# A change to a kernel

A Trainium2 kernel in raw Bass. Each change is traced through the code before it is run; then its result is given, and at the end why.

## The inputs

From the reference program:

~~~python
kernel_name = 'mk_decoder_postln_d2_seqx_r8_03e50f'
~~~

The reference program's inputs, by name, type and shape:

~~~text
x: float32 [128, 64, 128]
ctx_1024: float32 [128, 64, 128]
mask_Bx1xS2_if1: int32 [128, 1, 64]
L0_attn_Wq: float32 [128, 128]
L0_attn_Wk: float32 [128, 128]
L0_attn_Wv: float32 [256, 128]
L0_attn_Wg: float32 [256, 128]
L0_attn_Wgk1: float32 [32, 128]
L0_attn_Wgk2: float32 [128, 32]
L0_attn_bgk2: float32 [128]
L0_attn_Wout: float32 [128, 256]
L0_attn_rms_w: float32 [64]
L0_xattn_Wq: float32 [128, 128]
L0_xattn_bq: float32 [128]
L0_xattn_Wk: float32 [128, 128]
L0_xattn_bk: float32 [128]
L0_xattn_Wo: float32 [128, 128]
L0_xattn_bo: float32 [128]
L0_ffn_w_gate: float32 [512, 128]
L0_ffn_w_up: float32 [512, 128]
L0_ffn_w_down: float32 [128, 512]
L1_attn_W_attn: float32 [128, 384]
L1_attn_b_attn: float32 [384]
L1_attn_W_proj: float32 [128, 128]
L1_attn_b_proj: float32 [128]
L1_attn_temperature: float32 [1]
L1_xattn_Wq: float32 [128, 128]
L1_xattn_Wk: float32 [128, 128]
L1_xattn_Wv: float32 [128, 128]
L1_xattn_Wo: float32 [128, 128]
L1_ffn_base_w: float32 [128, 128]
L1_ffn_base_b: float32 [128]
L1_ffn_lora_A: float32 [128, 8]
L1_ffn_lora_B: float32 [8, 8, 128]
L1_ffn_router_w: float32 [8, 128]
L1_ffn_router_b: float32 [8]
~~~

## The kernel

This version passes the check below. Parts that the changes do not touch are left out, as marked.

~~~python
from contextlib import ExitStack
import numpy as np
import concourse.bass as bass
from concourse import mybir
SUBLAYERS = 6
NSEQ, SEQ, D = 128, 64, 128
P = 128
TILE = 2 * SEQ
NT = NSEQ * SEQ // TILE
G = 4
NG = NT // G
GW = G * TILE
H, HD = 16, 8
OH = H // 2
QH = H // 4
GH, GDK, GDV = 4, 32, 64
LEVELS = 6
HALF = SEQ // 2
# ... lines 19 to 21 left out
E, R = 8, 8
LN_EPS = 1e-5
# ... lines 24 to 33 left out
X = mybir.AxisListType.X
# ... lines 35 to 57 left out
    rows = np.zeros((P, 2, 32), np.float32)
# ... lines 59 to 84 left out
def back(g, p, t, k):
    groups, t = (t - k) // G, (t - k) % G
    g, p = g + groups, (p + groups) % 2
    if isinstance(g, int) and not 0 <= g < NG:
        return None
    return g, p, t
def drive(eng, early, halves, lag, peel=2):
    if not isinstance(halves, tuple):
        halves = (halves,)
    for part in range(G * len(halves)):
        early(0, 0, part)
    def group(g, p, last=False):
# ... lines 97 to 116 left out
    def new(self, *names):
        for n in names:
            self.sems[n] = self.nc.alloc_semaphore(name=f"{self.tag}_{n}")
# ... lines 120 to 126 left out
    def await_nth(self, eng, name, g, n, per):
        eng.wait_ge(self.sems[name], g * per + n)
# ... lines 129 to 131 left out
    def free_group(self, eng, name, g, per, turn=2):
        if not (isinstance(g, int) and g < turn):
            eng.wait_ge(self.sems[name], (g - turn) * per + per)
    def free_last(self, eng, name, g, t, k):
        if isinstance(g, int) and g * G + t < k:
            return
        eng.wait_ge(self.sems[name], g * G + (t + 1 - k))
# ... lines 139 to 144 left out
def tokens(sh, g, t=0, n=G):
    return sh.xs[:, bass.ds(g * GW + t * TILE, n * TILE)]
def vector_norm_tile(nc, eng, sh, b, c, g, p, t, out_ps):
    c.await_tile(eng, "out_done", g, t)
    if t == 0:
        c.free_group(eng, "norm", g, 1, turn=2)
    nc.vector.tensor_tensor(b.h[:, p, t, :], out_ps[:, t * D:(t + 1) * D], tokens(sh, g, t, 1), ALU.add) \
        .then_inc(c["h"], 1)
    vector_stats(nc, eng, b, c, g, p, t)
# ... lines 154 to 159 left out
    c.await_tile(eng, "stats", g, G - 1)
    nc.vector.tensor_tensor(b.dm[:, :], st[:, :, 1], st[:, :, 4], ALU.subtract).then_inc(c["moments"], 1)
    nc.vector.tensor_tensor(b.sm[:, :], st[:, :, 1], st[:, :, 4], ALU.add).then_inc(c["moments"], 1)
    nc.vector.tensor_tensor(b.sv[:, :], st[:, :, 2], st[:, :, 5], ALU.add).then_inc(c["moments"], 1)
    c.await_nth(eng, "moments", g, 3, 7)
    nc.vector.tensor_tensor(b.dm2[:, :], b.dm[:, :], b.dm[:, :], ALU.mult).then_inc(c["moments"], 1)
    nc.vector.tensor_scalar(b.mean[:, p, :], b.sm[:, :], 0.5, None, ALU.mult).then_inc(c["moments"], 1)
# ... lines 167 to 172 left out
def scalar_norm_group(nc, eng, sh, b, c, g, p):
    c.await_nth(eng, "moments", g, 7, 7)
    nc.scalar.activation(b.lnv[:, p, :], b.ve[:, p, :], ACT.Ln).then_inc(c["lnv"], 1)
    c.await_nth(eng, "lnv", g, 1, 1)
    c.free_group(eng, "newton", g, 4)
    nc.scalar.activation(b.rs0[:, p, :], b.lnv[:, p, :], ACT.Exp, scale=-0.5).then_inc(c["rs0"], 1)
# ... lines 179 to 190 left out
        last = nc.vector.tensor_scalar(tokens(sh, g, t, 1), b.h[:, p, t, :], b.mean[:, p, t:t + 1],
                                       b.rstd[:, p, t:t + 1], ALU.subtract, ALU.mult)
    last.then_inc(c["norm"], 1)
def pool_fetch(nc, eng, sh, b, c, g, p, bias=None):
    c.free_group(eng, "xT_done", g, 1)
    nc.gpsimd.tensor_copy(b.xg[:, p, :], tokens(sh, g)).then_inc(c["xg"], 1)
    if bias is not None:
        x = tokens(sh, g).rearrange("q (t d) -> q t d", d=D)
        nc.gpsimd.tensor_tensor(x, x, bias.unsqueeze(1).to_broadcast([P, G, D]), ALU.add) \
            .then_inc(c["xr"], 1)
def tensor_xT(nc, eng, sh, b, c, g, p, bank):
    c.await_nth(eng, "xg", g, 1, 1)
    for t in range(G):
        last = nc.tensor.transpose(bank[:, t * TILE:(t + 1) * TILE],
                                   b.xg[:, p, t * D:(t + 1) * D], sh.ident[:, :])
    last.then_inc(c["xT_done"], 1)
def scalar_xT(nc, eng, b, c, g, p, bank):
    c.await_nth(eng, "xT_done", g, 1, 1)
    nc.scalar.activation(b.xT[:, p, :], bank[:, :], ACT.Copy).then_inc(c["xT"], 1)
def common_buffers(sb, b):
    b.xg = sb("xg", [P, 2, GW], F32)
    b.xT = sb("xT", [P, 2, GW], F32)
    b.h = sb("h", [P, 2, G, D], F32)
    b.stats = sb("stats", [P, 2, G, 6], F32)
    b.mean = sb("mean", [P, 2, G], F32)
    b.ve = sb("ve", [P, 2, G], F32)
    b.dm, b.sm, b.sv, b.dm2, b.vn = (sb(n, [P, G], F32) for n in ("dm", "sm", "sv", "dm2", "vn"))
    b.rstd = sb("rstd", [P, 2, G], F32)
# ... lines 219 to 223 left out
COMMON_SEMS = ("xg", "xr", "xT_done", "xT", "out_done", "h", "stats", "moments", "lnv", "rs0", "newton", "norm")
def norm_buffers(sb, b):
    b.h = sb("h", [P, 2, G, D], F32)
    b.stats = sb("stats", [P, 2, G, 6], F32)
    b.dm, b.sm, b.sv, b.dm2, b.v1, b.v2, b.vv, b.shift = (
        sb(n, [P, G], F32) for n in ("dm", "sm", "sv", "dm2", "v1", "v2", "vv", "shift"))
    b.rstd = sb("rstd", [P, 2, G], F32)
    b.nshift = sb("nshift", [P, 2, G], F32)
# ... lines 232 to 234 left out
    c.await_tile(eng, "out_done", g, t)
    c.free_tile(eng, "norm", g, t)
# ... lines 237 to 244 left out
    c.await_tile(eng, "stats", g, G - 1)
    nc.gpsimd.tensor_tensor(b.dm[:, :], st[:, :, 1], st[:, :, 4], ALU.subtract).then_inc(c["rstd"], 1)
    nc.gpsimd.tensor_tensor(b.sm[:, :], st[:, :, 1], st[:, :, 4], ALU.add).then_inc(c["rstd"], 1)
    nc.gpsimd.tensor_tensor(b.sv[:, :], st[:, :, 2], st[:, :, 5], ALU.add).then_inc(c["rstd"], 1)
    c.await_nth(eng, "rstd", g, 3, NORM_OPS)
    nc.gpsimd.tensor_tensor(b.dm2[:, :], b.dm[:, :], b.dm[:, :], ALU.mult).then_inc(c["rstd"], 1)
    nc.gpsimd.tensor_scalar(b.v1[:, :], b.sv[:, :], 1.0 / D, LN_EPS, ALU.mult, ALU.add).then_inc(c["rstd"], 1)
    c.await_nth(eng, "rstd", g, 4, NORM_OPS)
    hold(eng, c)
    nc.gpsimd.tensor_scalar(b.v2[:, :], b.dm2[:, :], half / 2.0 / D, 1.0, ALU.mult, ALU.mult).then_inc(c["rstd"], 1)
    c.await_nth(eng, "rstd", g, 6, NORM_OPS)
    nc.gpsimd.tensor_tensor(b.vv[:, :], b.v1[:, :], b.v2[:, :], ALU.add).then_inc(c["rstd"], 1)
    c.await_nth(eng, "rstd", g, 7, NORM_OPS)
    c.free_group(eng, "norm", g, G)
    nc.gpsimd.tensor_tensor(b.rstd[:, p, :], b.vv[:, :], sh.neg_half[:, :], ALU.pow).then_inc(c["rstd"], 1)
    c.await_nth(eng, "rstd", g, 8, NORM_OPS)
    nc.gpsimd.tensor_tensor(b.shift[:, :], b.sm[:, :], b.rstd[:, p, :], ALU.mult).then_inc(c["rstd"], 1)
    c.await_nth(eng, "rstd", g, 9, NORM_OPS)
    hold(eng, c)
    nc.gpsimd.tensor_scalar(b.nshift[:, p, :], b.shift[:, :], -0.5, 1.0, ALU.mult, ALU.mult).then_inc(c["rstd"], 1)
# ... lines 265 to 270 left out
def tensor_scores(nc, S, still, spread, start=True, stop=True):
# ... lines 272 to 284 left out
    pp = t % 2
    c.await_tile(eng, "scores", g, t)
    m = mx[:, pp, :].rearrange("q (r j) -> q r j", j=QH)
    nc.vector.tensor_reduce(m, quads(S), X, ALU.max).then_inc(c["mx"], 1)
    c.await_tile(eng, "mx", g, t)
# ... lines 290 to 292 left out
def attention_over_keys(nc, sh, kind, a):
    causal = kind == "causal"
    masked = kind == "masked"
    with ExitStack() as ctx:
        b = Shared()
        def sb(name, shape, dt=F32):
            return ctx.enter_context(nc.sbuf_tensor(f"{kind}_{name}", shape, dt))
        def bank(name, n=1):
            return ctx.enter_context(nc.psum_tensor(f"{kind}_{name}", [P, n * 512], F32))
        norm_buffers(sb, b)
        b.xg = sb("xg", [P, 2, GW])
        b.xT = sb("xT", [P, 2, GW])
# ... lines 305 to 311 left out
        mx = sb("mx", [P, 2, H])
# ... lines 313 to 320 left out
            ones = sb("ones", [P, P])
# ... lines 322 to 331 left out
        S = bank("S", 4)
        T, E_ = bank("T"), bank("E")
        OB = [bank("O0"), bank("O1")]
# ... lines 335 to 339 left out
        loads = [(wq[:, :], a["wq"]), (wk[:, :], a["wk"]), (wo[:, :], a["wo"]), (wv[:, :], a["wv"]),
                 (heads[:, :], sh.dram["quad_heads"]), (sum_rows[:, :, :], sh.dram["sum_rows"])]
# ... lines 342 to 349 left out
        NW = 16 * len(loads)
# ... lines 351 to 391 left out
            def slot(g, p, t):
                if (n := back(g, p, t, 3)) and n[2] == G - 1:
                    pool_moments(nc, pool, sh, b, c, n[0], n[1])
# ... lines 395 to 413 left out
            def turn_x(g, p):
                if causal:
                    c.free_group(pe, "v", g, 2, turn=1)
                else:
                    c.await_nth(pe, "kT", g, 1, 1)
                c.await_nth(pe, "xg", g, 1, 1)
                for t in range(G):
                    last = nc.tensor.transpose(E_[:, t * TILE:(t + 1) * TILE], b.xg[:, p, t * D:(t + 1) * D],
                                               sh.ident[:, :])
                last.then_inc(c["xT_done"], 1)
# ... lines 424 to 570 left out
                nc.vector.tensor_scalar(bv_all[:, :], ones[:, :], bv[:, 0:1], None, ALU.mult).then_inc(c["prep"], 1)
                nc.vector.reciprocal(qscale[:, :], temp[:, :]).then_inc(c["prep"], 1)
                nc.vector.tensor_copy(bias_left[:, :], bias_left_f[:, :]).then_inc(c["prep"], 1)
                nc.vector.tensor_copy(bias_right[:, :], bias_right_f[:, :]).then_inc(c["prep"], 1)
                dve.wait_ge(c["prep"], 4)
                nc.vector.tensor_scalar(bq[:, :], bq[:, :], qscale[:, 0:1], None, ALU.mult).then_inc(c["prep"], 1)
# ... lines 577 to 581 left out
                nc.vector.tensor_copy(mask_f[:, :], mask_i[:, :]).then_inc(c["prep"], 1)
# ... lines 583 to 594 left out
            def slot(g, p, t):
                if n := back(g, p, t, 3):
                    weighted(*n)
                if n := back(g, p, t, 0):
                    vector_softmax_in(nc, dve, c, S, mx, pe_in, n[0], n[2])
                if n := back(g, p, t, 3):
                    gg, p2, tt = n
                    if tt == 0:
                        c.await_nth(dve, "xr" if causal else "xg", gg, 1, 1)
                    vector_residual(nc, dve, sh, b, c, gg, p2, tt, OB[tt % 2][:, 2 * P:2 * P + D])
            drive(dve, lambda g, p, part: None, (lambda g, p, t: None, slot), 3, peel=4)
def attention_over_queries(nc, sh, a):
    with ExitStack() as ctx:
        b = Shared()
        def sb(name, shape, dt=F32):
            return ctx.enter_context(nc.sbuf_tensor(f"cross_{name}", shape, dt))
        def bank(name, n=1):
            return ctx.enter_context(nc.psum_tensor(f"cross_{name}", [P, n * 512], F32))
        norm_buffers(sb, b)
        b.xg = sb("xg", [P, 2, GW])
        b.xT = sb("xT", [P, 2, GW])
# ... lines 616 to 624 left out
        mx = sb("mx", [P, 2, H])
# ... lines 626 to 628 left out
        sums, rinv = sb("sums", [P, 2, H]), sb("rinv", [P, 2, H])
        oT = sb("oT", [P, 2, 2, SEQ])
        S = bank("S", 4)
        E_ = bank("E")
        OB = bank("O", 2)
        OUT = bank("OUT")
# ... lines 635 to 639 left out
        loads = [(wq[:, :], a["wq"]), (wk[:, :], a["wk"]), (wo[:, :], a["wo"]),
                 (heads[:, :], sh.dram["quad_heads"]),
                 (bq[:, :], a["bq"].rearrange("(n a) -> n a", a=1)), (bk[:, :], a["bk"].rearrange("(n a) -> n a", a=1)),
                 (bo[:, :], a["bo"].rearrange("(a n) -> a n", a=1).to_broadcast([P, D]))]
        NW = 16 * len(loads)
# ... lines 645 to 797 left out
            nc.vector.tensor_scalar(bq[:, :], bq[:, :], qscale[:, 0:1], None, ALU.mult).then_inc(c["prep"], 1)
# ... lines 799 to 804 left out
                c.await_tile(dve, "sums", g, t)
# ... lines 806 to 814 left out
            def slot(g, p, t):
                if n := back(g, p, t, 0):
                    vector_softmax_in(nc, dve, c, S, mx, pe_in, n[0], n[2])
                if n := back(g, p, t, 3):
                    gg, p2, tt = n
                    if tt == 0:
                        c.await_nth(dve, "xr", gg, 1, 1)
                    vector_residual(nc, dve, sh, b, c, gg, p2, tt, OUT[:, tt * D:(tt + 1) * D])
                if n := back(g, p, t, 1):
                    scale_values(*n)
# ... lines 825 to 830 left out
def gated_linear_attention(nc, sh, a):
    with ExitStack() as ctx:
        b = Shared()
        def sb(name, shape, dt=F32):
            return ctx.enter_context(nc.sbuf_tensor(f"gla_{name}", shape, dt))
        def bank(name, n=1):
            return ctx.enter_context(nc.psum_tensor(f"gla_{name}", [P, n * 512], F32))
        VW = GH * GDV
        b.xg, b.xT = sb("xg", [P, 2, GW]), sb("xT", [P, 2, GW])
# ... lines 840 to 872 left out
        OB, OUT = bank("OB"), bank("OUT")
# ... lines 874 to 880 left out
        UP, FINE, LOW, AT, R = LEVELS - 2, 2, LEVELS - 1, LEVELS, 5
# ... lines 882 to 991 left out
        def _(pe):
# ... lines 993 to 998 left out
            def turn_x(g, p):
                c.await_nth(pe, "xg", g, 1, 1)
                if g >= 1:
                    c.await_nth(pe, "ex", g - 1, G, G)
                for t in range(G):
                    last = nc.tensor.transpose(EA[:, t * TILE:(t + 1) * TILE],
                                               b.xg[:, p, t * D:(t + 1) * D], sh.ident[:, :])
                last.then_inc(c["xT_done"], 1)
# ... lines 1007 to 1023 left out
            def decay_sums(g, p, t):
                for s_ in range(2):
                    rows = slice(s_ * SEQ, (s_ + 1) * SEQ)
# ... lines 1027 to 1029 left out
            def gram(g, p, i):
                free_back(pe, "at", g, i, AT, 1)
                for level in range(LEVELS):
# ... lines 1033 to 1038 left out
                    for t in range(2):
                        for s_ in range(2):
                            for h in range(GH):
                                rows = slice(h * GDK, (h + 1) * GDK)
# ... lines 1043 to 1053 left out
            def mix(g, p, i):
                await_pair(pe, "at", g, i, AT, AT)
                free_back(pe, "o", g, i, 1, 1)
                for t in range(2):
                    for h in range(GH):
                        for s_ in range(2):
                            rows = slice(s_ * SEQ, (s_ + 1) * SEQ)
# ... lines 1061 to 1064 left out
            def turn(g, i, bank_):
# ... lines 1066 to 1136 left out
        def _(act):
# ... lines 1138 to 1141 left out
            def inputs(g, p):
                c.await_nth(act, "xT_done", g, 1, 1)
                c.free_group(act, "vg_done", g, G)
                nc.scalar.activation(b.xT[:, p, :], EA[:, :], ACT.Copy).then_inc(c["xT"], 1)
# ... lines 1146 to 1167 left out
            def gates(g, p):
                c.await_nth(act, "vg", g, G, G)
                c.free_group(act, "yg", g, 2)
                nc.scalar.activation(gate[:, p, :, :], vg[:, p, :, VW:], ACT.Silu).then_inc(c["gate"], 1)
                nc.scalar.preload_act_table_set("natural_log_exp_and_others")
# ... lines 1173 to 1181 left out
            def cross(g, i):
                await_pair(act, "gram", g, i, 1, 1)
                free_back(act, "o_done", g, i, 1, 2)
                for s_ in range(2):
                    rows = slice(s_ * SEQ, s_ * SEQ + HALF)
# ... lines 1187 to 1189 left out
            def outputs(g, p, i):
                await_pair(act, "o_done", g, i, 1, 1)
                if i == 0:
                    c.free_group(act, "y", g, 2)
                nc.scalar.activation(o[:, p, 2 * i:2 * i + 2, :], OB[:, :].rearrange("q (t n) -> q t n", n=VW), ACT.Copy) \
                    .then_inc(c["o"], 1)
# ... lines 1196 to 1200 left out
            def turned(g, i, bank_):
                await_pair(act, "yT_done", g, i, 1, 1)
                free_pair(act, "out_done", g, i, 1, 1)
                nc.scalar.activation(yT[:, i, :, :], bank_[:, :].rearrange("q (t n) -> q t n", n=VW), ACT.Copy) \
                    .then_inc(c["yT"], 1)
            def normalise(g, p, t):
                c.await_nth(act, "rstd", g, 4, 4)
                nc.scalar.activation(tokens(sh, g, t, 1), b.h[:, p, t, :], ACT.Identity,
                                     bias=b.nshift[:, p, t:t + 1], scale=b.rstd[:, p, t:t + 1]).then_inc(c["norm"], 1)
# ... lines 1210 to 1255 left out
        def _(dve):
# ... lines 1257 to 1292 left out
            def place(g, p, i):
# ... lines 1294 to 1306 left out
                base = (LEVELS - 2) * HALF
# ... lines 1308 to 1324 left out
            def refine_roots(g):
# ... lines 1326 to 1331 left out
                c.await_nth(dve, "r", g, 4, R)
                c.free_group(dve, "y", g, 2, turn=1)
                nc.vector.tensor_tensor(rs[:, :], r3[:, :], r0[:, :], ALU.mult).then_inc(c["r"], 1)
            def scaled(g, p, i):
                c.await_nth(dve, "r", g, R, R)
# ... lines 1337 to 1342 left out
            def residual(g, p, i):
                if i == 0:
                    c.free_group(dve, "norm", g, G)
                await_pair(dve, "out_done", g, i, 1, 1)
# ... lines 1347 to 1350 left out
                for t in (2 * i, 2 * i + 1):
                    nc.vector.bn_stats(b.stats[:, p, t, :], b.h[:, p, t, :]).then_inc(c["stats"], 1)
            def moments(g, p):
                c.await_nth(dve, "stats", g, G, G)
                c.free_group(dve, "rstd", g, 4)
                for t in range(G):
                    nc.vector.bn_aggr(b.mv[:, p, t, :], b.stats[:, p, t, :]).then_inc(c["moments"], 1)
# ... lines 1358 to 1384 left out
def quantised_ffn(nc, sh, a):
    with ExitStack() as ctx:
        b = Shared()
        def sb(name, shape, dt=F32):
            return ctx.enter_context(nc.sbuf_tensor(f"ffn_{name}", shape, dt))
        def bank(name, dt=F32):
            return ctx.enter_context(nc.psum_tensor(f"ffn_{name}", [P, 512 if dt == F32 else 1024], dt))
# ... lines 1392 to 1395 left out
        neg_half = sb("neg_half", [P, G])
# ... lines 1397 to 1402 left out
        ones = sb("ones", [P, P])
        ident = sb("ident", [P, P], F16)
# ... lines 1405 to 1407 left out
        xp, xr = sb("xp", [P, 2, GW]), sb("xr", [P, 2, GW])
# ... lines 1409 to 1414 left out
        XT, HT = bank("XT", F16), bank("HT", F16)
        OUT = [bank("OUT0"), bank("OUT1")]
# ... lines 1417 to 1422 left out
        loads = [(w[0][:, :], a["w_gate_T"]), (w[1][:, :], a["w_up_T"]),
                 (w[2][:, :].rearrange("q (n d) -> q n d", n=NCH), a["w_down_T"].rearrange("(n q) d -> q n d", q=P))]
        NW = 16 * len(loads)
# ... lines 1426 to 1428 left out
        def _(sp):
            for dst, src in loads:
                sp.dma_start(dst, src).then_inc(c["weights"], 16)
            sp.wait_ge(c["weights"], NW)
        @block.gpsimd
        def _(pool):
            nc.gpsimd.memset(ones[:, :], 1.0).then_inc(c["ones"], 1)
            nc.gpsimd.memset(back_off[:, :], -HALF_OFFSET).then_inc(c["ones"], 1)
            nc.gpsimd.memset(neg_half[:, :], -0.5).then_inc(c["ones"], 1)
            pool.wait_ge(c["ones"], 3)
            pool.wait_ge(c["prep"], 1)
            def early(g, p, part):
                if part == 0:
# ... lines 1442 to 1455 left out
                    nc.gpsimd.tensor_scalar(xr[:, p, :], xp[:, p, :], 1.0, ROUND_HALF, ALU.mult, ALU.add) \
                        .then_inc(c["xr"], 1)
# ... lines 1458 to 1466 left out
            def quantise_inner(g, p, t):
# ... lines 1468 to 1470 left out
                nc.gpsimd.tensor_scalar(hr[:, t % 2, :], hh[:, t % 2, :], hs[:, p, t:t + 1], ROUND_HALF,
                                        ALU.mult, ALU.add).then_inc(c["hr"], 1)
# ... lines 1473 to 1477 left out
            def norm_scales(g, p):
                c.await_nth(pool, "moments", g, G, G)
# ... lines 1480 to 1484 left out
                nc.gpsimd.tensor_tensor(b.rstd[:, p, :], b.ve[:, p, :], neg_half[:, :], ALU.pow).then_inc(c["rstd"], 1)
# ... lines 1486 to 1492 left out
            def slot(g, p, t):
                if n := back(g, p, t, 1):
                    quantise_inner(*n)
                if (n := back(g, p, t, 3)) and n[2] == G - 1:
                    norm_scales(n[0], n[1])
            drive(pool, early, slot, 3, peel=4)
        @block.tensor
        def _(pe):
            pe.wait_ge(c["ones"], 3)
            pe.wait_ge(c["wabs"], 3)
            nc.tensor.matmul(WS[:, 0:3], ones[:, :], wabs[:, :], start=True, stop=True).then_inc(c["wsum"], 1)
            pe.wait_ge(c["prep"], 1)
            def early(g, p, part):
                if part == 2:
                    c.await_nth(pe, "xr", g, 1, 1)
                    c.free_group(pe, "xqT", g, 1, turn=1)
                    for t in range(G):
                        last = nc.tensor.transpose(XT[:, t * P:(t + 1) * P],
                                                   low_half(xr[:, p, t * D:(t + 1) * D]), ident[:, :])
                    last.then_inc(c["xqT_done"], 1)
            def slot(g, p, t):
                if n := back(g, p, t, 0):
                    gg, pp, tt = n
# ... lines 1516 to 1520 left out
                if n := back(g, p, t, 2):
# ... lines 1522 to 1533 left out
                    last.then_inc(c["out_done"], 1)
            drive(pe, early, slot, 2, peel=4)
        @block.scalar
        def _(act):
            nc.scalar.preload_act_table_set("silu_and_others")
            act.wait_ge(c["ones"], 3)
            def early(g, p, part):
                if part == 2:
                    c.await_nth(act, "xqT_done", g, 1, 1)
                    c.free_group(act, "gu", g, 2 * G)
                    nc.scalar.activation(xqT[:, p, :], XT[:, 0:GW], ACT.Identity, bias=back_off[:, 0:1]) \
                        .then_inc(c["xqT"], 1)
            def normalise(g, p):
                c.await_nth(act, "rstd", g, 4, 4)
                for t in range(G):
                    last = nc.scalar.activation(tokens(sh, g, t, 1), b.h[:, p, t, :], ACT.Identity,
                                                bias=b.nshift[:, p, t:t + 1], scale=b.rstd[:, p, t:t + 1])
                last.then_inc(c["norm"], 1)
            def slot(g, p, t):
                if n := back(g, p, t, 0):
                    gg, pp, tt = n
# ... lines 1555 to 1558 left out
                    nc.scalar.activation(sg[:, tt % 2, :], GB[tt % 2][:, :], ACT.Silu,
                                         scale=gs[:, pp, tt:tt + 1]).then_inc(c["sg"], 1)
# ... lines 1561 to 1570 left out
        def _(dve):
            dve.wait_ge(c["weights"], NW)
# ... lines 1573 to 1575 left out
            nc.vector.tensor_copy(ident[:, :], sh.ident[:, :]).then_inc(c["wprep"], 1)
# ... lines 1577 to 1580 left out
            nc.vector.reciprocal(wscale[:, :], wmean[:, :]).then_inc(c["wprep"], 1)
# ... lines 1582 to 1585 left out
            for i in range(3):
                nc.vector.tensor_scalar(wr[i][:, :], w[i][:, :], wscale[:, i:i + 1], ROUND, ALU.mult, ALU.add) \
# ... lines 1588 to 1593 left out
            for i in range(3):
                last = nc.vector.tensor_scalar(wi[i][:, :], w[i][:, :], ROUND, None, ALU.subtract)
            last.then_inc(c["prep"], 1)
            def early(g, p, part):
# ... lines 1598 to 1602 left out
                nc.vector.tensor_reduce(am0[:, p, :], tokens(sh, g).rearrange("q (t d) -> q t d", d=D), X, ALU.max,
# ... lines 1604 to 1608 left out
                nc.vector.reciprocal(xs_[:, p, :], am[:, p, :]).then_inc(c["xscale"], 1)
            def gate_up(g, p, t):
                c.await_tile(dve, "sg", g, t)
                c.await_nth(dve, "gu", 2 * g, 2 * t + 2, G)
                c.free_last(dve, "hr", g, t, 2)
                nc.vector.tensor_tensor(hh[:, t % 2, :], UB[t % 2][:, :], sg[:, t % 2, :], ALU.mult) \
                    .then_inc(c["hh"], 1)
            def largest(g, p, t):
                c.await_tile(dve, "hh", g, t)
                nc.vector.tensor_reduce(hm[:, p, t:t + 1], hh[:, t % 2, :], X, ALU.max, apply_absolute_value=True) \
                    .then_inc(c["hm"], 1)
            def scale_inner(g, p, t):
                s = slice(t, t + 1)
# ... lines 1622 to 1628 left out
                nc.vector.reciprocal(hs[:, p, s], h3[:, p, s]).then_inc(c["hscale"], 1)
            def residual(g, p, t):
                c.await_tile(dve, "out_done", g, t)
                c.await_tile(dve, "ho", g, t)
                if t == 0:
                    c.free_group(dve, "norm", g, 1)
                nc.vector.scalar_tensor_tensor(b.h[:, p, t, :], OUT[t % 2][:, t * D:(t + 1) * D],
                                               ho[:, p, t:t + 1], tokens(sh, g, t, 1), ALU.mult, ALU.add) \
                    .then_inc(c["h"], 1)
            def stats(g, p, t):
                c.await_tile(dve, "h", g, t)
                nc.vector.bn_stats(b.stats[:, p, t, :], b.h[:, p, t, :]).then_inc(c["stats"], 1)
            def moments(g, p):
                c.await_tile(dve, "stats", g, G - 1)
                c.free_group(dve, "rstd", g, 4)
                hold(dve, c)
                for t in range(G):
                    nc.vector.bn_aggr(b.mv[:, p, t, :], b.stats[:, p, t, :]).then_inc(c["moments"], 1)
            def slot(g, p, t):
                cur, out = back(g, p, t, 1), back(g, p, t, 3)
                if cur:
                    gate_up(*cur)
                if out:
                    residual(*out)
                if cur:
                    largest(*cur)
                if out:
                    stats(*out)
                if cur:
                    scale_inner(*cur)
                if out and out[2] == G - 1:
                    moments(out[0], out[1])
            drive(dve, early, slot, 3, peel=4)
def lora_mixture(nc, sh, a):
    with ExitStack() as ctx:
# ... lines 1664 to 1691 stand in the diff
                sp.dma_start(dst, src).then_inc(c["weights"], 16)
# ... lines 1693 to 1796 stand in the diff
    quantised_ffn(nc, sh, {k[7:]: v for k, v in d.items() if k.startswith("L0_ffn_")})
def run_mixture(nc, sh, d):
    lora_mixture(nc, sh, {k[7:]: v for k, v in d.items() if k.startswith("L1_ffn_")})
def decoder(nc, d, out, sublayers=SUBLAYERS):
    sh = Shared()
    sh.dram = d
    with ExitStack() as ctx:
        sh.xs = ctx.enter_context(nc.sbuf_tensor("xs", [P, NT * D], F32))
        sh.ident = ctx.enter_context(nc.sbuf_tensor("ident_sb", [P, P], F32))
        sh.neg_half = ctx.enter_context(nc.sbuf_tensor("neg_half", [P, G], F32))
        x_in = d["x"].rearrange("(t s) k d -> (s k) t d", s=2)
        x_out = out.rearrange("(t s) k d -> (s k) t d", s=2)
        with ExitStack() as c1:
            loaded = c1.enter_context(nc.semaphore("loaded"))
            block = c1.enter_context(nc.Block())
            @block.sync
            def _(sp):
                for n in range(8):
                    sp.dma_start(sh.xs[:, n * 8 * D:(n + 1) * 8 * D].rearrange("q (t d) -> q t d", d=D),
                                 x_in[:, n * 8:(n + 1) * 8, :]).then_inc(loaded, 16)
                sp.dma_start(sh.ident[:, :], d["ident"]).then_inc(loaded, 16)
                sp.wait_ge(loaded, 9 * 16)
            @block.gpsimd
            def _(pool):
                nc.gpsimd.memset(sh.neg_half[:, :], -0.5)
        for n in SEQUENCE[:sublayers]:
            n(nc, sh, d)
        with ExitStack() as c1:
            stored = c1.enter_context(nc.semaphore("stored"))
            block = c1.enter_context(nc.Block())
            @block.sync
            def _(sp):
                for n in range(8):
                    sp.dma_start(x_out[:, n * 8:(n + 1) * 8, :],
# ... lines 1831 to 1837 left out
def run_causal(nc, sh, d):
    w, bias = d["L1_attn_W_attn"], d["L1_attn_b_attn"]
    attention_over_keys(nc, sh, "causal", dict(
        wq=w[:, 0:D], wk=w[:, D:2 * D], wv=d["L1_attn_Wv_parity"], wo=d["L1_attn_W_proj"],
        bq=bias[0:D], bk=bias[D:2 * D], bv=bias[2 * D:3 * D], bo=d["L1_attn_b_proj"],
# ... lines 1843 to 1851 left out
def lay_out(inputs):
    a = {k: np.asarray(v) for k, v in inputs.items()}
    ctx = a.pop("ctx_1024")
    a["ctx_T"] = ctx.reshape(NSEQ * SEQ, D).T
# ... lines 1856 to 1867 left out
def kernel(**inputs):
# ... lines 1869 to 1880 left out
~~~

## The check

Each version is built for the chip and then run in the instruction-level simulator with its race detector on. The run must end, and the outputs must be finite and agree with the reference within bounds. A version can fail by a data race, a semaphore race, a deadlock, NaN or inf, wrong values, a read of memory that it has not written, or a refusal by the build. The simulator fills memory that was never written with NaN and refuses most reads of bytes that still belong to an earlier tile. The race detector takes semaphore waits and drains, with what follows from them, as order. Queue order serves between TensorE's matmuls and transposes, except in the row-tile case below; on another engine it does not order a compute instruction's write after an earlier compute instruction's read, whatever the distance. It also counts as data races, when nothing orders them, two engines on one PSUM bank and 32-partition quadrant, reads included; two matmuls from different row tiles of one tiling mode into one bank and quadrant; and two Pool instructions in which different Q7 cores both read or both write the same 16 partitions, the cores being counted from each operand's start partition. A wait on an engine's compute instruction covers its earlier compute instructions. Most reads of SBUF or PSUM bytes last written under another tensor's name are refused, padding included.

## Change 1, to the kernel above

~~~diff
--- before.py
+++ after.py
@@ -1664,28 +1664,42 @@
         b = Shared()
         def sb(name, shape, dt=F32):
             return ctx.enter_context(nc.sbuf_tensor(f"mix_{name}", shape, dt))
-        def bank(name):
-            return ctx.enter_context(nc.psum_tensor(f"mix_{name}", [P, 512], F32))
-        common_buffers(sb, b)
-        base = sb("base", [P, D])
-        small = sb("small", [P, E + R])
-        lora = sb("lora", [E * R, D])
-        base_b, router_b = sb("base_b", [P, D]), sb("router_b", [P, E])
-        lg, lg2, ee = sb("lg", [P, G, E]), sb("lg2", [P, G, E]), sb("ee", [P, G, E])
-        mx, esum, rm = sb("mx", [P, G]), sb("esum", [P, G]), sb("rm", [P, G])
+        def bank(name, n=1):
+            return ctx.enter_context(nc.psum_tensor(f"mix_{name}", [P, n * 512], F32))
+        W = E + R
+        xT = sb("xT", [P, 4, GW])
+        b.h = sb("h", [P, 2, G, D])
+        b.stats, b.mv = sb("stats", [P, 2, G, 6]), sb("mv", [P, 2, G, 2])
+        b.ve, b.rstd, b.shift, b.nshift = (sb(n, [P, 2, G]) for n in ("ve", "rstd", "shift", "nshift"))
+        weights, small = sb("weights", [P, D]), sb("small", [P, W])
+        lora = sb("lora", [P, D])
+        b3, rest1, rest2, part = (sb(n, [3, D + E]) for n in ("b3", "rest1", "rest2", "part"))
+        cut0, cut1, cut2 = (sb(n, [3, D + E], BF16) for n in ("cut0", "cut1", "cut2"))
+        bias, ones = sb("bias", [3, 2, D], BF16), sb("ones", [3, P], BF16)
+        small_bias = sb("small_bias", [3, G, W], BF16)
+        mx, esum, rm = (sb(n, [P, G]) for n in ("mx", "esum", "rm"))
+        lg, ee = sb("lg", [P, G, E]), sb("ee", [P, G, E])
         gt = sb("gt", [P, G, E], BF16)
-        outer = sb("outer", [P, 2, G, E, R])
-        outerT = sb("outerT", [E * R, 2, GW])
-        EA, EB, EC = bank("EA"), bank("EB"), bank("EC")
-        OUT = [bank("OUT0"), bank("OUT1")]
+        outer = sb("outer", [P, 2, G, E * R])
+        outerT = sb("outerT", [P, 2, 2, TILE])
+        OUT = [bank(f"OUT{i}", 2) for i in range(2)]
+        SM = [bank(f"SM{i}") for i in range(2)]
+        XT, OT = bank("XT"), bank("OT")
         c = Counts(ctx, nc, "mix")
-        c.new(*COMMON_SEMS, "weights", "prep", "small", "lg", "lg2", "ee", "route", "outer", "outerT_done", "outerT")
+        c.new("weights", "zeros", "split", "scaled", "xT_done", "xT", "small", "mx", "lg", "ee", "route", "outer",
+              "outerT_done", "outerT", "out_done", "h", "stats", "moments", "rstd", "norm")
         block = ctx.enter_context(nc.Block())
-        loads = [(base[:, :], a["base_w_T"]), (small[:, 0:E], a["router_w_T"]), (small[:, E:], a["lora_A"]),
-                 (lora[:, :], a["lora_B"].rearrange("e r n -> (e r) n")),
-                 (base_b[:, :], a["base_b"].rearrange("(a n) -> a n", a=1).to_broadcast([P, D])),
-                 (router_b[:, :], a["router_b"].rearrange("(a n) -> a n", a=1).to_broadcast([P, E]))]
+        loads = [(b3[:, 0:D], a["base_b"].rearrange("(a n) -> a n", a=1).to_broadcast([3, D])),
+                 (b3[:, D:], a["router_b"].rearrange("(a n) -> a n", a=1).to_broadcast([3, E])),
+                 (weights[:, :], a["base_w_T"]), (small[:, 0:E], a["router_w_T"]), (small[:, E:], a["lora_A"]),
+                 (lora[0:E * R, :], a["lora_B"].rearrange("e r n -> (e r) n")),
+                 (lora[E * R:P, :], a["lora_B"].rearrange("e r n -> (e r) n"))]
         NW = 16 * len(loads)
+        def logits_of(g):
+            return SM[g % 2][:, 0:G * W].rearrange("q (t n) -> q t n", n=W)
+        def free(eng, name, g, per, turn):
+            if g >= turn:
+                eng.wait_ge(c[name], (g - turn + 1) * per)
         @block.sync
         def _(sp):
             for dst, src in loads:
@@ -1693,104 +1707,178 @@
             sp.wait_ge(c["weights"], NW)
         @block.gpsimd
         def _(pool):
-            pool.wait_ge(c["weights"], NW)
-            def early(g, p, part):
-                if part == 0:
-                    pool_fetch(nc, pool, sh, b, c, g, p, base_b[:, :])
-            drive(pool, early, lambda g, p, t: None, 0)
+            nc.gpsimd.memset(ones[:, :], 1.0).then_inc(c["zeros"], 1)
+            pool.wait_ge(c["zeros"], 1)
+            nc.gpsimd.memset(small_bias[:, :, :], 0.0).then_inc(c["zeros"], 1)
+            pool.wait_ge(c["zeros"], 2)
+            def norm_scales(g, p):
+                c.await_nth(pool, "moments", g, G, G)
+                free(pool, "norm", g, G, 2)
+                nc.gpsimd.tensor_scalar(b.ve[:, p, :], b.mv[:, p, :, 1], 1.0, LN_EPS, ALU.mult, ALU.add) \
+                    .then_inc(c["rstd"], 1)
+                c.await_nth(pool, "rstd", g, 1, 4)
+                nc.gpsimd.tensor_tensor(b.rstd[:, p, :], b.ve[:, p, :], sh.neg_half[:, :], ALU.pow) \
+                    .then_inc(c["rstd"], 1)
+                c.await_nth(pool, "rstd", g, 2, 4)
+                nc.gpsimd.tensor_tensor(b.shift[:, p, :], b.mv[:, p, :, 0], b.rstd[:, p, :], ALU.mult) \
+                    .then_inc(c["rstd"], 1)
+                c.await_nth(pool, "rstd", g, 3, 4)
+                nc.gpsimd.tensor_scalar(b.nshift[:, p, :], b.shift[:, p, :], -1.0, 1.0, ALU.mult, ALU.mult) \
+                    .then_inc(c["rstd"], 1)
+            for g in range(NG):
+                norm_scales(g, g % 2)
         @block.tensor
         def _(pe):
-            pe.wait_ge(c["prep"], 1)
-            def early(g, p, part):
-                if part == 0:
-                    c.free_group(pe, "xT", g, 1, turn=1)
-                    tensor_xT(nc, pe, sh, b, c, g, p, EA)
-                if part == 1:
-                    c.await_nth(pe, "xT", g, 1, 1)
-                    c.free_group(pe, "outer", g, 1, turn=1)
-                    for t in range(G):
-                        last = nc.tensor.matmul(EB[:, t * (E + R):(t + 1) * (E + R)],
-                                                b.xT[:, p, t * TILE:(t + 1) * TILE], small[:, :],
-                                                start=True, stop=True)
-                    last.then_inc(c["small"], 1)
-                if part == 3:
-                    c.await_nth(pe, "outer", g, 1, 1)
-                    c.free_group(pe, "outerT", g, 1, turn=1)
-                    for t in range(G):
-                        last = nc.tensor.matmul(EC[0:E * R, t * TILE:(t + 1) * TILE],
-                                                outer[:, p, t, :, :].rearrange("q e r -> q (e r)"), sh.ident[:, :],
-                                                start=True, stop=True)
-                    last.then_inc(c["outerT_done"], 1)
-            def slot(g, p, t):
-                if n := back(g, p, t, 0):
-                    gg, pp, tt = n
-                    c.await_nth(pe, "outerT", gg, 1, 1)
-                    c.free_last(pe, "h", gg, tt, 2)
-                    nc.tensor.matmul(OUT[tt % 2][:, tt * D:(tt + 1) * D], b.xT[:, pp, tt * TILE:(tt + 1) * TILE], base[:, :],
+            pe.wait_ge(c["weights"], NW)
+            pe.wait_ge(c["zeros"], 2)
+            pe.wait_ge(c["split"], 10)
+            pe.wait_ge(c["scaled"], 1)
+            def turn_x(g):
+                free(pe, "xT", g, 1, 1)
+                for t in range(G):
+                    last = nc.tensor.transpose(XT[:, t * TILE:(t + 1) * TILE], tokens(sh, g, t, 1), sh.ident[:, :])
+                last.then_inc(c["xT_done"], 1)
+            def routes(g):
+                c.await_nth(pe, "xT", g, 1, 1)
+                free(pe, "outer", g, 1, 2)
+                nc.tensor.matmul(SM[g % 2][:, 0:G * W], ones[:, :], small_bias[:, :, :].rearrange("q t n -> q (t n)"),
+                                 start=True, stop=False)
+                for t in range(G):
+                    last = nc.tensor.matmul(SM[g % 2][:, t * W:(t + 1) * W], xT[:, g % 4, t * TILE:(t + 1) * TILE],
+                                            small[:, :], start=False, stop=t == G - 1)
+                last.then_inc(c["small"], 1)
+            def turn_outer(g, p):
+                c.await_nth(pe, "outer", g, 1, 1)
+                free(pe, "outerT", g, 1, 1)
+                for i in range(2):
+                    last = nc.tensor.matmul(OT[:, i * TILE:(i + 1) * TILE],
+                                            outer[:, p, 2 * i:2 * i + 2, :].rearrange("q t n -> q (t n)"),
+                                            sh.ident[:, :], start=True, stop=True)
+                last.then_inc(c["outerT_done"], 1)
+            def outputs(g, p):
+                free(pe, "h", g, 1, 2)
+                out = OUT[g % 2]
+                for i in range(2):
+                    nc.tensor.matmul(out[:, i * 512:i * 512 + 2 * D], ones[:, :], bias[:, :, :].rearrange("q t n -> q (t n)"),
                                      start=True, stop=False)
-                    nc.tensor.matmul(OUT[tt % 2][:, tt * D:(tt + 1) * D], outerT[:, pp, tt * TILE:(tt + 1) * TILE],
-                                     lora[:, :], start=False, stop=True).then_inc(c["out_done"], 1)
-            drive(pe, early, slot, 0)
+                for t in range(G):
+                    at = t // 2 * 512 + t % 2 * D
+                    nc.tensor.matmul(out[:, at:at + D], xT[:, g % 4, t * TILE:(t + 1) * TILE], weights[:, :],
+                                     start=False, stop=False)
+                c.await_nth(pe, "outerT", g, 1, 1)
+                for t in (0, 3, 1, 2):
+                    rows, at = slice((t % 2) * E * R, (t % 2 + 1) * E * R), t // 2 * 512 + t % 2 * D
+                    last = nc.tensor.matmul(out[:, at:at + D], outerT[rows, p, t // 2, :], lora[rows, :],
+                                            start=False, stop=t in (1, 2))
+                last.then_inc(c["out_done"], 1)
+            for g in range(-3, NG):
+                if g >= 0:
+                    turn_outer(g, g % 2)
+                if g + 3 < NG:
+                    turn_x(g + 3)
+                if g >= 0:
+                    outputs(g, g % 2)
+                if 0 <= g + 2 < NG:
+                    routes(g + 2)
         @block.scalar
         def _(act):
             nc.scalar.preload_act_table_set("natural_log_exp_and_others")
-            def early(g, p, part):
-                if part == 0:
-                    c.free_group(act, "out_done", g, G)
-                    scalar_xT(nc, act, b, c, g, p, EA)
-                if part == 2:
-                    c.await_nth(act, "lg2", g, 1, 1)
-                    nc.scalar.activation(ee[:, :, :], lg2[:, :, :], ACT.Exp).then_inc(c["ee"], 1)
-                if part == 3:
-                    c.await_nth(act, "outerT_done", g, 1, 1)
-                    c.free_group(act, "out_done", g, G)
-                    nc.scalar.activation(outerT[:, p, :], EC[0:E * R, :], ACT.Copy).then_inc(c["outerT"], 1)
-            def slot(g, p, t):
-                if (n := back(g, p, t, 1)) and n[2] == G - 1:
-                    scalar_norm_group(nc, act, sh, b, c, n[0], n[1])
-            drive(act, early, slot, 1)
+            def inputs(g):
+                c.await_nth(act, "xT_done", g, 1, 1)
+                free(act, "out_done", g, 1, 4)
+                nc.scalar.activation(xT[:, g % 4, :], XT[:, :], ACT.Copy).then_inc(c["xT"], 1)
+            def exponentials(g):
+                c.await_nth(act, "lg", g, 1, 1)
+                nc.scalar.activation(ee[:, :, :], lg[:, :, :], ACT.Exp).then_inc(c["ee"], 1)
+            def turned(g, p):
+                c.await_nth(act, "outerT_done", g, 1, 1)
+                free(act, "out_done", g, 1, 2)
+                nc.scalar.activation(outerT[:, p, :, :].rearrange("q i n -> q (i n)"), OT[:, 0:2 * TILE], ACT.Copy) \
+                    .then_inc(c["outerT"], 1)
+            def normalise(g, p):
+                c.await_nth(act, "rstd", g, 4, 4)
+                for t in range(G):
+                    nc.scalar.activation(tokens(sh, g, t, 1), b.h[:, p, t, :], ACT.Identity,
+                                         bias=b.nshift[:, p, t:t + 1], scale=b.rstd[:, p, t:t + 1]).then_inc(c["norm"], 1)
+            for g in range(-3, NG + 2):
+                if 0 <= g < NG:
+                    turned(g, g % 2)
+                if 0 <= g + 1 < NG:
+                    exponentials(g + 1)
+                if g + 3 < NG:
+                    inputs(g + 3)
+                if g >= 2:
+                    normalise(g - 2, g % 2)
         @block.vector
         def _(dve):
             dve.wait_ge(c["weights"], NW)
-            nc.vector.tensor_scalar(lora[:, :], lora[:, :], 2.0, None, ALU.mult).then_inc(c["prep"], 1)
-            def early(g, p, part):
-                logits = EB[:, 0:G * (E + R)].rearrange("q (t n) -> q t n", n=E + R)
-                R_ = 4
-                if part == 1:
-                    c.await_nth(dve, "small", g, 1, 1)
-                    nc.vector.tensor_tensor(lg[:, :, :], logits[:, :, 0:E],
-                                            router_b[:, :].unsqueeze(1).to_broadcast([P, G, E]), ALU.add) \
-                        .then_inc(c["lg"], 1)
-                    c.await_nth(dve, "lg", g, 1, 1)
-                    nc.vector.tensor_reduce(mx[:, :], lg[:, :, :], X, ALU.max).then_inc(c["route"], 1)
-                    c.await_nth(dve, "route", g, 1, R_)
-                    nc.vector.tensor_tensor(lg2[:, :, :], lg[:, :, :], mx[:, :].unsqueeze(2).to_broadcast([P, G, E]),
-                                            ALU.subtract).then_inc(c["lg2"], 1)
-                if part == 2:
-                    c.await_nth(dve, "ee", g, 1, 1)
-                    nc.vector.tensor_reduce(esum[:, :], ee[:, :, :], X, ALU.add).then_inc(c["route"], 1)
-                    c.await_nth(dve, "route", g, 2, R_)
-                    nc.vector.reciprocal(rm[:, :], esum[:, :]).then_inc(c["route"], 1)
-                    c.await_nth(dve, "route", g, 3, R_)
-                    nc.vector.tensor_tensor(gt[:, :, :], ee[:, :, :], rm[:, :].unsqueeze(2).to_broadcast([P, G, E]),
-                                            ALU.mult).then_inc(c["route"], 1)
-                    c.await_nth(dve, "route", g, 4, R_)
-                    c.free_group(dve, "outerT_done", g, 1)
-                    nc.vector.tensor_tensor(outer[:, p, :, :, :],
-                                            logits[:, :, E:].unsqueeze(2).to_broadcast([P, G, E, R]),
-                                            gt[:, :, :].unsqueeze(3).to_broadcast([P, G, E, R]),
-                                            ALU.mult).then_inc(c["outer"], 1)
-            def slot(g, p, t):
-                if n := back(g, p, t, 0):
-                    gg, pp, tt = n
-                    if tt == 0:
-                        c.await_nth(dve, "xr", gg, 1, 1)
-                    vector_norm_tile(nc, dve, sh, b, c, gg, pp, tt, OUT[tt % 2])
-                    if tt == G - 1:
-                        vector_moments(nc, dve, b, c, gg, pp)
-                if (n := back(g, p, t, 1)) and n[2] == G - 1:
-                    vector_norm_group(nc, dve, sh, b, c, n[0], n[1])
-            drive(dve, early, slot, 1)
+            nc.vector.tensor_copy(cut0[:, :], b3[:, :]).then_inc(c["split"], 1)
+            nc.vector.tensor_scalar(lora[:, :], lora[:, :], 2.0, None, ALU.mult).then_inc(c["scaled"], 1)
+            dve.wait_ge(c["split"], 1)
+            nc.vector.tensor_tensor(rest1[:, :], b3[:, :], cut0[:, :], ALU.subtract).then_inc(c["split"], 1)
+            dve.wait_ge(c["split"], 2)
+            nc.vector.tensor_copy(cut1[:, :], rest1[:, :]).then_inc(c["split"], 1)
+            dve.wait_ge(c["split"], 3)
+            nc.vector.tensor_tensor(rest2[:, :], rest1[:, :], cut1[:, :], ALU.subtract).then_inc(c["split"], 1)
+            dve.wait_ge(c["split"], 4)
+            nc.vector.tensor_copy(cut2[:, :], rest2[:, :]).then_inc(c["split"], 1)
+            nc.vector.tensor_scalar(part[:, :], cut0[:, :], sh.ident[0:3, 0:1], None, ALU.mult).then_inc(c["split"], 1)
+            dve.wait_ge(c["split"], 6)
+            nc.vector.scalar_tensor_tensor(rest1[:, :], cut1[:, :], sh.ident[0:3, 1:2], part[:, :], ALU.mult, ALU.add) \
+                .then_inc(c["split"], 1)
+            dve.wait_ge(c["split"], 7)
+            nc.vector.scalar_tensor_tensor(b3[:, :], cut2[:, :], sh.ident[0:3, 2:3], rest1[:, :], ALU.mult, ALU.add) \
+                .then_inc(c["split"], 1)
+            dve.wait_ge(c["split"], 8)
+            dve.wait_ge(c["zeros"], 2)
+            nc.vector.tensor_copy(bias[:, :, :], b3[:, 0:D].unsqueeze(1).to_broadcast([3, 2, D])).then_inc(c["split"], 1)
+            nc.vector.tensor_copy(small_bias[:, :, 0:E], b3[:, D:].unsqueeze(1).to_broadcast([3, G, E])) \
+                .then_inc(c["split"], 1)
+            def logits(g):
+                c.await_nth(dve, "small", g, 1, 1)
+                x = logits_of(g)[:, :, 0:E]
+                nc.vector.tensor_reduce(mx[:, :], x, X, ALU.max).then_inc(c["mx"], 1)
+                c.await_nth(dve, "mx", g, 1, 1)
+                nc.vector.tensor_tensor(lg[:, :, :], x, mx[:, :].unsqueeze(2).to_broadcast([P, G, E]), ALU.subtract) \
+                    .then_inc(c["lg"], 1)
+            def gates(g, p):
+                c.await_nth(dve, "ee", g, 1, 1)
+                nc.vector.tensor_reduce(esum[:, :], ee[:, :, :], X, ALU.add).then_inc(c["route"], 1)
+                c.await_nth(dve, "route", g, 1, 3)
+                nc.vector.reciprocal(rm[:, :], esum[:, :]).then_inc(c["route"], 1)
+                c.await_nth(dve, "route", g, 2, 3)
+                nc.vector.tensor_tensor(gt[:, :, :], ee[:, :, :], rm[:, :].unsqueeze(2).to_broadcast([P, G, E]), ALU.mult) \
+                    .then_inc(c["route"], 1)
+                c.await_nth(dve, "route", g, 3, 3)
+                free(dve, "outerT_done", g, 1, 2)
+                nc.vector.tensor_tensor(
+                    outer[:, p, :, :].rearrange("q j (e r) -> q j e r", r=R),
+                    logits_of(g)[:, :, E:].unsqueeze(2).to_broadcast([P, G, E, R]),
+                    gt[:, :, :].unsqueeze(3).to_broadcast([P, G, E, R]), ALU.mult).then_inc(c["outer"], 1)
+            def residual(g, p):
+                c.await_nth(dve, "out_done", g, 1, 1)
+                free(dve, "norm", g, G, 2)
+                nc.vector.tensor_tensor(b.h[:, p, :, :].rearrange("q (i t) d -> q i (t d)", i=2),
+                                        OUT[p][:, :].rearrange("q (i n) -> q i n", n=512)[:, :, 0:2 * D],
+                                        tokens(sh, g).rearrange("q (i n) -> q i n", i=2), ALU.add) \
+                    .then_inc(c["h"], 1)
+                c.await_nth(dve, "h", g, 1, 1)
+                for t in range(G):
+                    nc.vector.bn_stats(b.stats[:, p, t, :], b.h[:, p, t, :]).then_inc(c["stats"], 1)
+            def moments(g, p):
+                c.await_nth(dve, "stats", g, G, G)
+                free(dve, "rstd", g, 4, 2)
+                for t in range(G):
+                    nc.vector.bn_aggr(b.mv[:, p, t, :], b.stats[:, p, t, :]).then_inc(c["moments"], 1)
+            for g in range(-1, NG + 1):
+                if g + 1 < NG:
+                    logits(g + 1)
+                if g >= 1:
+                    residual(g - 1, (g - 1) % 2)
+                if g + 1 < NG:
+                    gates(g + 1, (g + 1) % 2)
+                if g >= 1:
+                    moments(g - 1, (g - 1) % 2)
 def run_gla(nc, sh, d):
     gated_linear_attention(nc, sh, {k[8:]: v for k, v in d.items() if k.startswith("L0_attn_")})
 def run_ffn(nc, sh, d):
~~~

### Trace

1. Hunks, all in `lora_mixture` (NG = 16, G = 4, W = 16, E*R = 64).
- Hunk 1: new buffers `xT` (4 slots), `b.mv`, `lora` on 128 rows, `b3`, `rest1/2`, `part`, `cut0..2`, `bias`, `ones`, `small_bias`, `outerT` [P,2,2,TILE]; banks `OUT` 2×2, `SM` 2, `XT`, `OT`; new semaphores; seven loads; helpers `logits_of`, `free`.
- Hunk 2: Pool does two memsets and `norm_scales`; PE runs `turn_x`, `routes`, `turn_outer`, `outputs`; ACT runs `inputs`, `exponentials`, `turned`, `normalise`; DVE splits the biases, then `logits`, `gates`, `residual`, `moments`. The `xg`/`xr` waits go with `pool_fetch`.

2. Space. PSUM: 2·2 + 2 + 1 + 1 = 8 banks, all of them; the sublayer allocates no other. SBUF per partition: `xs` 32 KiB, `xT` 8 KiB, `h` 4 KiB, `outer` 2 KiB, `outerT` 2 KiB, far below the limit.

3. Prologue. `split` counts: cut0 1, rest1 2, cut1 3, rest2 4, cut2 5, part 6, rest1 7, b3 8, bias 9, small_bias 10; PE waits for 10. Is `rest1` rewritten while `rest2` still reads it? `wait_ge(split, 6)` precedes the rewrite. `b3` is rewritten after wait 7, its readers were 1 and 2. `small_bias` columns E: come from the Pool memset, and `dve.wait_ge(c["zeros"], 2)` orders the DVE write after it. The `[3,1]` scalars from `sh.ident` start at partition 0 like the inputs. Row r of `b3` ends as cut r, already bf16, so summing three rows through `ones` restores the bias. Both halves of `lora` are loaded, and PE waits on `scaled`.

4. Deadlock? PE g=-3: `turn_x(0)`; ACT `inputs(0)`, xT=1. PE g=-2: `turn_x(1)` needs xT≥1, `routes(0)` gives small=1. DVE `logits(0)`, ACT g=-1 `exponentials(0)`, DVE `gates(0)` gives outer=1. PE g=-1: `turn_x(2)` needs xT≥2 (ACT g=-2). PE g=0: `turn_outer(0)`, `turn_x(3)` needs xT≥3 from ACT g=-1, which follows ee=1; `outputs(0)` needs outerT≥1 from `turned(0)`, first in ACT g=0. Middle, DVE g=8: `logits(9)` needs `routes(9)` (PE g=7); `residual(7)` needs out_done≥8 (PE g=7) and norm≥24, `normalise(5)` at the end of ACT g=7, which needs rstd≥24 from `moments(5)` (DVE g=6). ACT g=7 `inputs(10)` needs out_done≥7 (PE g=6). End: DVE g=16 does `residual(15)`, `moments(15)`; ACT g=17 does `normalise(15)` on slot 17%2 = 1. Every wait points to an earlier trip.

5. Reuse of single buffers. `mx`, `lg`: `logits(g+1)` follows `gates(g)`, which waited ee≥g+1, so ACT's read of `lg` is done, and that Exp waited on lg≥g+1, the last reader of `mx`. `ee`: `exponentials(g+1)` waits lg≥g+2, a DVE instruction later than the `gates(g)` readers. `esum`, `rm`, `gt`: `gates(g+1)` waits ee≥g+2, whose chain passes through `logits(g+1)`, issued after the `outer` product of g; a wait covers earlier instructions of that engine.

6. Slots. `outer`: outerT_done≥g-1. `outerT`: out_done≥g-1. `xT[g%4]`: out_done≥g-3 covers `outputs(g-4)` and the earlier `routes(g-4)`. `h`: norm≥4(g-1); its `bn_stats` readers lie upstream through moments and rstd. `mv`: rstd≥4(g-1). `stats` slot p: `bn_aggr(g-2)` reaches norm through Pool. `ve`, `shift`, `rstd`, `nshift`: `free(pool, "norm", g, G, 2)`. Pool operands all start at partition 0 with 128 rows, and each step waits on the previous count. These all hold.

7. `xs`. `turn_x(g)` now reads `tokens` directly; `normalise(g)` overwrites them after rstd ← moments ← h ← out_done≥g+1, which is later on PE than `turn_x(g)` and covers the DVE read too. The bias no longer touches `xs`, so `xr` is not needed.

8. Two engines on one bank? `XT`: xT≥g before the write, xT_done before the read. `OT`: outerT≥g and outerT_done likewise. `SM[g%2]`: outer≥g-1, the last DVE read of group g-2; no ACT access. `OUT[g%2]`: h≥g-1; only DVE reads. In `residual(g-1, (g-1)%2)` the bank matches. No pair is left open.

9. Accumulation. In `routes` one `start=True` writes columns 0:64, then four matmuls add on disjoint 16-column slices. In `outputs` each bank gets one `start=True` over its columns 0:256; tile t sits at 0, 128, 512, 640, matching the `(i t)` view in `residual`. `turn_outer` makes rows 0:64 tile 2i and rows 64:128 tile 2i+1, which `outerT[rows, p, t // 2, :]` reads correctly. Its second `start=True` in `OT` clears bits only, nothing accumulates. Values are consistent.

10. Row tiles in `outputs`. The new lora matmuls contract over 64 partitions: `rows = slice((t % 2) * E * R, (t % 2 + 1) * E * R)`. In the order `(0, 3, 1, 2)`:
- t=0: rows 0:64, at=0, first bank.
- t=3: rows 64:128, at=640, second bank.
- t=1: rows 64:128, at=128, first bank.
- t=2: rows 0:64, at=512, second bank.
So the first bank is written by t=0 (row tile at 0) and t=1 (row tile at 64), the second by t=3 (64) and t=2 (0), all on 128 output partitions, so every quadrant. All four have K=64, one tiling mode. The Trainium skill, "PSUM — Partial Sum Buffer", states that different row tiles may not access one bank together, that software must synchronise them, and that disjoint columns of a bank and quadrant still collide. Is anything between t=0 and t=1? Only the t=3 matmul; no semaphore is incremented or awaited inside the loop, the sole `then_inc` is on `last`. `c.await_nth(pe, "outerT", g, 1, 1)` stands before all four. The ordering avoids adjacent pairs: 0→3 and 1→2 differ in bank, 3→1 shares the row tile. Could a chain 0→3→1 order the pair? For the pair (0,1) itself, two row tiles on one bank, the check grants no queue order, and the chain holds no wait or drain; 3→1→2 fails likewise for (3,2). The passing version used rows 0:64 only. The pairs (0,1) and (3,2) are unordered, first in `outputs(0)`.

11. Remaining places. The K=3 bias matmuls use a different tiling mode from the K=128 and K=64 ones. `SM[g+2]`'s and later groups' writes come after this point. Mixing bf16 and fp32 matmuls into one fp32 group: the Trainium skill does not say it is refused. `bn_aggr` and the Pool `pow` have legal SBUF operands. The body of `Counts` is partly left out.

12. Weighing. Counts, slots, banks, first writes and values close in steps 2 to 9. Step 10 leaves two matmuls of different row tiles, one mode, on one bank and quadrant with no wait or drain, on every schedule. The doubt is whether the deliberate order with an intervening matmul is accepted; the stated rule makes no such allowance. The forecast is a data race on `OUT[0]` in `outputs(0)`.

Verdict before the run: it fails with a data race (chance of passing: 35 in 100).

### Result

The version failed with a data race.

~~~text
PsumBankConflict: PSUM bank conflict (core 0): PE WRITE(mix_OUT0) and the earlier PE WRITE(mix_OUT0) both use PSUM bank 0, partitions 0-31, and nothing orders them: the earlier instruction is PE instruction #14454 and engine PE is only synchronized with PE instructions through #14443. PSUM collision: two Tensor Engine matmuls from different row tiles (stationary operands at SBUF partitions 0 and 64, tiling mode 64x128) write the same PSUM bank quadrant (partitions 0-127 and 0-127) without ordering. The PE array runs different row tiles of one tiling mode concurrently; on trn2 this is NRT error 1004 (PSUM_COLLISION) at 4 or more fp32 columns per matmul and silently wrong sums at 1-2 columns.
Prior Instruction I-21885 :  PE Matmult wait:S[mix_outerT]>=1 out=[dt.float32@mix_OUT0_set:[[1024, 128], [1, 128]]] in=[dt.float32@mix_lora_set:[[128, 64], [1, 128]], dt.float32@mix_outerT_set:[[512, 64], [1, 128]]] start_tensor_calc=False stop_tensor_calc=False tile_size=(64, 128) tile_position=(0, 0) 
Current Instruction I-21887 :  PE Matmult out=[dt.float32@mix_OUT0_set+128:[[1024, 128], [1, 128]]] in=[dt.float32@mix_lora_set+8192:[[128, 64], [1, 128]], dt.float32@mix_outerT_set+32768:[[512, 64], [1, 128]]] start_tensor_calc=False stop_tensor_calc=True tile_size=(64, 128) tile_position=(64, 0) 
~~~

## Trying a fix

Step 10 found it. Instruction I-21885, #14454, is t=0 at tile position (0, 0); I-21887 is t=1 at (64, 0). Both write `mix_OUT0` bank 0 in mode 64x128, while PE is synchronised only through #14443. A completion wait must separate pair (0, 3) from pair (1, 2).

~~~diff
--- before.py
+++ after.py
@@ -1687,5 +1687,5 @@
         XT, OT = bank("XT"), bank("OT")
         c = Counts(ctx, nc, "mix")
-        c.new("weights", "zeros", "split", "scaled", "xT_done", "xT", "small", "mx", "lg", "ee", "route", "outer",
+        c.new("weights", "zeros", "split", "scaled", "xT_done", "xT", "small", "mx", "lg", "ee", "route", "outer", "first_pair",
               "outerT_done", "outerT", "out_done", "h", "stats", "moments", "rstd", "norm")
         block = ctx.enter_context(nc.Block())
@@ -1768,7 +1768,11 @@
                 c.await_nth(pe, "outerT", g, 1, 1)
                 for t in (0, 3, 1, 2):
+                    if t == 1:
+                        c.await_nth(pe, "first_pair", g, 1, 1)
                     rows, at = slice((t % 2) * E * R, (t % 2 + 1) * E * R), t // 2 * 512 + t % 2 * D
                     last = nc.tensor.matmul(out[:, at:at + D], outerT[rows, p, t // 2, :], lora[rows, :],
                                             start=False, stop=t in (1, 2))
+                    if t == 3:
+                        last.then_inc(c["first_pair"], 1)
                 last.then_inc(c["out_done"], 1)
             for g in range(-3, NG):
~~~

The increment on t=3 also covers t=0, and the wait before t=1 holds t=2 behind it, so both banks' row-tile pairs become ordered. The count rises once per group and `await_nth` asks for g + 1, already issued, so no deadlock follows. The semaphore list grows to 21 names, below the earlier 22. Accumulation order is unchanged. The remaining risk is a second fault beyond `outputs(0)`, where the first run stopped. Chance of passing: 85 in 100.

The patched version passed the check.

The pass bears out the cause: with `first_pair` awaited before t=1, no row-tile pair on a bank is left unordered. t=3 before t=2 is covered by the same wait, though no run reported that pair. This cures the fault and keeps the change's layout. Making t=1 also wait for t=3 is slightly more than the banks need. The patched version was not run on a chip.

## Why change 1 failed

The rule stands in the message and in the Trainium skill, "PSUM — Partial Sum Buffer": different row tiles may not use one bank at once, and software must synchronise them. The lora matmuls of the earlier kernel used rows 0:64 only.

A chip is exposed too: message and skill give error 1004 from 4 columns, and these write 128. Whether the t=3 matmul happens to space the pair on a chip: not run.

The trace in hindsight. The forecast was right. Step 10 decided it; its columns 0, 640, 128, 512 recount correctly. Its second pair, t=3 and t=2, was not reported by the run that failed, and the patched version orders it as well. Step 4 is false in "Every wait points to an earlier trip": `outputs(g)` waits on `turned(g)`, which waits on `turn_outer(g)`, all in trip g; no cycle results. Step 6 overreaches in giving all Pool operands 128 rows: the memsets of `ones` and `small_bias` write 3 rows, which does no harm, since `pool.wait_ge(c["zeros"], 1)` stands between them. The message settles step 12's doubt: an intervening matmul is not order. Step 11 guessed on the K=3 tiling mode and on mixing bf16 with fp32 matmuls; the patched version keeps both, and its pass shows only that the check accepts them, not which tiling mode K=3 takes. The wait counts rested on a partly left-out `Counts`.

To carry over. When a change makes matmuls contract over partition slices that start at different partitions, such as 0 and 64, tabulate row tile against PSUM bank and output quadrant for each matmul. A bank and quadrant written from different row tiles of one tiling mode needs a wait or an explicit drain between them or a new layout, since reordering the matmuls does not order them.
